# Filler matmuls on the tensor engine in the message-convolution batches of the last graph layer

A Trainium2 kernel in raw Bass, reviewed for correctness before it was run.

## The reference

~~~python
import numpy as np
import jax
import jax.numpy as jnp
def _softmax(x, axis=-1):
    return jax.nn.softmax(x, axis=axis)
def _gelu(x):
    return jax.nn.gelu(x, approximate=True)
def _silu(x):
    return jax.nn.silu(x)
def _sigmoid(x):
    return jax.nn.sigmoid(x)
def _layernorm(x, axis=-1, eps=1e-05):
    m = jnp.mean(x, axis=axis, keepdims=True)
    v = jnp.var(x, axis=axis, keepdims=True)
    return (x - m) / jnp.sqrt(v + eps)
def _scatter_add(tgt, idx, src, axis=0):
    return tgt.at[idx].add(src)
def _segment_sum(src, seg, n):
    return jax.ops.segment_sum(src, seg, n)
kernel_name = 'mk_gnn_preln_d4_gnn_r32_9c6296'
def setup_inputs(seed: int=0):
    np.random.seed(seed)
    _w = jnp.asarray
    def _rec_inputs():
        import jax
        import jax.numpy as jnp
        _gk = jax.random.key(seed)
        x = -0.000202 + 1 * jax.random.normal(jax.random.fold_in(_gk, 1), (3125, 128), jnp.float32)
        src = jax.random.randint(jax.random.fold_in(_gk, 2), (50000,), 0, 3125, jnp.int32)
        dst = jax.random.randint(jax.random.fold_in(_gk, 3), (50000,), 0, 3125, jnp.int32)
        _o = jnp.argsort(dst, stable=True)
        src = src[_o]
        dst = dst[_o]
        edge_attr_16 = 0.000189758 + 1.00013 * jax.random.normal(jax.random.fold_in(_gk, 12), (50000, 16), jnp.float32)
        edge_attr_4 = 0.000227908 + 0.99994 * jax.random.normal(jax.random.fold_in(_gk, 13), (50000, 4), jnp.float32)
        edge_attr_8 = jax.random.uniform(jax.random.fold_in(_gk, 14), (50000, 8), jnp.float32, 0.0, 0.999999)
        node_type_4 = jax.random.randint(jax.random.fold_in(_gk, 16), (3125,), 0, 4, jnp.int32)
        return (x, src, dst, edge_attr_16, edge_attr_4, edge_attr_8, node_type_4)
    x, src, dst, edge_attr_16, edge_attr_4, edge_attr_8, node_type_4 = _rec_inputs()
    def _L0_gnn_setup():
        import jax, jax.numpy as jnp
        import numpy as np
        N_NODES = 50000
        N_EDGES = 25000
        DIM = 128
        N_LAYERS = 3
        def _sage_mean_layer(h, edge_src, edge_dst, deg):
            msg = h[edge_src]
            agg = jax.ops.segment_sum(msg, edge_dst, num_segments=h.shape[0])
            neigh = agg / deg[:, None]
            return h + neigh
        key = jax.random.key(seed)
        k1, k2, k3 = jax.random.split(key, 3)
        h = jax.random.normal(k1, (N_NODES, DIM), dtype=jnp.float32)
        edge_src = jax.random.randint(k2, (N_EDGES,), 0, N_NODES, dtype=jnp.int32)
        edge_dst = jax.random.randint(k3, (N_EDGES,), 0, N_NODES, dtype=jnp.int32)
        return {'h': h, 'edge_src': edge_src, 'edge_dst': edge_dst}
    _L0_gnn_all = _L0_gnn_setup()
    _L0_gnn_in = {k: v for k, v in _L0_gnn_all.items() if k in ()}
    del _L0_gnn_all
    def _L1_gnn_setup():
        import jax, jax.numpy as jnp
        import numpy as np
        NEG_SLOPE = 0.01
        def _scatter_mean(vals, idx, num_segments):
            s = jax.ops.segment_sum(vals, idx, num_segments=num_segments)
            cnt = jax.ops.segment_sum(jnp.ones((vals.shape[0],), vals.dtype), idx, num_segments=num_segments)
            return s / jnp.maximum(cnt, 1.0)[:, None]
        key = jax.random.key(seed)
        ks = jax.random.split(key, 8)
        N, E = (3125, 100000)
        node_emb, edge_emb = (128, 16)
        d_in = node_emb + 2 * edge_emb
        x = jax.random.normal(ks[0], (N, node_emb), dtype=jnp.float32)
        edge_index = jax.random.randint(ks[1], (2, E), 0, N, dtype=jnp.int32)
        edge_attr = jax.random.normal(ks[2], (E, edge_emb), dtype=jnp.float32)
        W1 = jax.random.normal(ks[3], (d_in, node_emb), dtype=jnp.float32) * (1.0 / np.sqrt(d_in))
        b1 = jax.random.normal(ks[4], (node_emb,), dtype=jnp.float32) * 0.01
        W2 = jax.random.normal(ks[5], (node_emb, node_emb), dtype=jnp.float32) * (1.0 / np.sqrt(node_emb))
        b2 = jax.random.normal(ks[6], (node_emb,), dtype=jnp.float32) * 0.01
        return {'x': x, 'edge_index': edge_index, 'edge_attr': edge_attr, 'W1': W1, 'b1': b1, 'W2': W2, 'b2': b2}
    _L1_gnn_all = _L1_gnn_setup()
    _L1_gnn_in = {k: v for k, v in _L1_gnn_all.items() if k in ('W1', 'b1', 'W2', 'b2')}
    del _L1_gnn_all
    def _L2_gnn_setup():
        import jax, jax.numpy as jnp
        import numpy as np
        N = 50000
        E = 18750
        H = 4
        C = 32
        IN = 128
        NEG_SLOPE = 0.2
        key = jax.random.key(seed)
        ks = jax.random.split(key, 6)
        s = 1.0 / np.sqrt(IN)
        return {'x': jax.random.normal(ks[0], (N, IN), dtype=jnp.float32), 'edge_index': jax.random.randint(ks[1], (2, E), 0, N, dtype=jnp.int64), 'W_l': jax.random.normal(ks[2], (H * C, IN), dtype=jnp.float32) * s, 'b_l': jnp.zeros((H * C,), jnp.float32), 'W_r': jax.random.normal(ks[3], (H * C, IN), dtype=jnp.float32) * s, 'b_r': jnp.zeros((H * C,), jnp.float32), 'att': jax.random.normal(ks[4], (H, C), dtype=jnp.float32) * s, 'bias': jnp.zeros((H * C,), jnp.float32)}
    _L2_gnn_all = _L2_gnn_setup()
    _L2_gnn_in = {k: v for k, v in _L2_gnn_all.items() if k in ('W_l', 'b_l', 'W_r', 'b_r', 'att', 'bias')}
    del _L2_gnn_all
    def _L3_gnn_setup():
        import jax, jax.numpy as jnp
        import numpy as np
        MUL = 32
        N_NODES = 512
        N_EDGES = 8192
        AVG_NEIGH = 16.0
        N_SPECIES = 4
        RADIAL_DIM = 8
        INV_SQRT3 = 0.5773502691896258
        key = jax.random.key(seed)
        ks = jax.random.split(key, 14)
        f32 = jnp.float32
        return {'node_features': jax.random.normal(ks[0], (N_NODES, 4 * MUL), dtype=f32), 'edge_sh': jax.random.normal(ks[1], (N_EDGES, 4), dtype=f32), 'radial_embedding': jax.random.uniform(ks[2], (N_EDGES, RADIAL_DIM), dtype=f32), 'W_up_s': jax.random.normal(ks[3], (MUL, MUL), dtype=f32), 'W_up_v': jax.random.normal(ks[4], (MUL, MUL), dtype=f32), 'W_r1': jax.random.normal(ks[5], (RADIAL_DIM, RADIAL_DIM), dtype=f32), 'W_r2': jax.random.normal(ks[6], (RADIAL_DIM, 4 * MUL), dtype=f32), 'W_dn_s': jax.random.normal(ks[7], (2 * MUL, 2 * MUL), dtype=f32), 'W_dn_v': jax.random.normal(ks[8], (2 * MUL, MUL), dtype=f32), 'W_sk_s': jax.random.normal(ks[9], (N_SPECIES, MUL, 2 * MUL), dtype=f32), 'W_sk_v': jax.random.normal(ks[10], (N_SPECIES, MUL, MUL), dtype=f32), 'senders': jax.random.randint(ks[11], (N_EDGES,), 0, N_NODES), 'receivers': jax.random.randint(ks[12], (N_EDGES,), 0, N_NODES), 'node_species': jax.random.randint(ks[13], (N_NODES,), 0, N_SPECIES)}
    _L3_gnn_all = _L3_gnn_setup()
    _L3_gnn_in = {k: v for k, v in _L3_gnn_all.items() if k in ('W_up_s', 'W_up_v', 'W_r1', 'W_r2', 'W_dn_s', 'W_dn_v', 'W_sk_s', 'W_sk_v')}
    del _L3_gnn_all
    return {'x': x, 'src': src, 'dst': dst, 'edge_attr_16': edge_attr_16, 'edge_attr_4': edge_attr_4, 'edge_attr_8': edge_attr_8, 'node_type_4': node_type_4, 'L1_gnn_W1': _L1_gnn_in['W1'], 'L1_gnn_b1': _L1_gnn_in['b1'], 'L1_gnn_W2': _L1_gnn_in['W2'], 'L1_gnn_b2': _L1_gnn_in['b2'], 'L2_gnn_W_l': _L2_gnn_in['W_l'], 'L2_gnn_b_l': _L2_gnn_in['b_l'], 'L2_gnn_W_r': _L2_gnn_in['W_r'], 'L2_gnn_b_r': _L2_gnn_in['b_r'], 'L2_gnn_att': _L2_gnn_in['att'], 'L2_gnn_bias': _L2_gnn_in['bias'], 'L3_gnn_W_up_s': _L3_gnn_in['W_up_s'], 'L3_gnn_W_up_v': _L3_gnn_in['W_up_v'], 'L3_gnn_W_r1': _L3_gnn_in['W_r1'], 'L3_gnn_W_r2': _L3_gnn_in['W_r2'], 'L3_gnn_W_dn_s': _L3_gnn_in['W_dn_s'], 'L3_gnn_W_dn_v': _L3_gnn_in['W_dn_v'], 'L3_gnn_W_sk_s': _L3_gnn_in['W_sk_s'], 'L3_gnn_W_sk_v': _L3_gnn_in['W_sk_v']}
def reference(x, src, dst, edge_attr_16, edge_attr_4, edge_attr_8, node_type_4, L1_gnn_W1, L1_gnn_b1, L1_gnn_W2, L1_gnn_b2, L2_gnn_W_l, L2_gnn_b_l, L2_gnn_W_r, L2_gnn_b_r, L2_gnn_att, L2_gnn_bias, L3_gnn_W_up_s, L3_gnn_W_up_v, L3_gnn_W_r1, L3_gnn_W_r2, L3_gnn_W_dn_s, L3_gnn_W_dn_v, L3_gnn_W_sk_s, L3_gnn_W_sk_v):
    import jax
    import jax.numpy as jnp
    def _L0_gnn_ref(h, edge_src, edge_dst):
        import jax, jax.numpy as jnp
        import numpy as np
        N_NODES = 50000
        N_EDGES = 25000
        DIM = 128
        N_LAYERS = 3
        def _sage_mean_layer(h, edge_src, edge_dst, deg):
            msg = h[edge_src]
            agg = jax.ops.segment_sum(msg, edge_dst, num_segments=h.shape[0])
            neigh = agg / deg[:, None]
            return h + neigh
        n = h.shape[0]
        deg = jax.ops.segment_sum(jnp.ones((edge_dst.shape[0],), dtype=h.dtype), edge_dst, num_segments=n)
        deg = jnp.maximum(deg, 1.0)
        res = h
        tmp = h
        for i in range(N_LAYERS):
            tmp = _sage_mean_layer(tmp, edge_src, edge_dst, deg)
            res = res + tmp / (1.0 + i)
        return res
    def _L1_gnn_ref(x, edge_index, edge_attr, W1, b1, W2, b2):
        import jax, jax.numpy as jnp
        import numpy as np
        NEG_SLOPE = 0.01
        def _scatter_mean(vals, idx, num_segments):
            s = jax.ops.segment_sum(vals, idx, num_segments=num_segments)
            cnt = jax.ops.segment_sum(jnp.ones((vals.shape[0],), vals.dtype), idx, num_segments=num_segments)
            return s / jnp.maximum(cnt, 1.0)[:, None]
        N = x.shape[0]
        row, col = (edge_index[0], edge_index[1])
        rec_attr = _scatter_mean(edge_attr, row, N)
        sent_attr = _scatter_mean(edge_attr, col, N)
        out = jnp.concatenate([x, rec_attr, sent_attr], axis=1)
        h = out @ W1 + b1
        h = jnp.where(h >= 0, h, NEG_SLOPE * h)
        return h @ W2 + b2
    def _L2_gnn_ref(x, edge_index, W_l, b_l, W_r, b_r, att, bias):
        import jax, jax.numpy as jnp
        import numpy as np
        N = 50000
        E = 18750
        H = 4
        C = 32
        IN = 128
        NEG_SLOPE = 0.2
        n = x.shape[0]
        loops = jnp.arange(n, dtype=edge_index.dtype)
        src = jnp.concatenate([edge_index[0], loops])
        dst = jnp.concatenate([edge_index[1], loops])
        x_l = (x @ W_l.T + b_l).reshape(n, H, C)
        x_r = (x @ W_r.T + b_r).reshape(n, H, C)
        z = jax.nn.leaky_relu(x_l[src] + x_r[dst], NEG_SLOPE)
        e = jnp.einsum('ehc,hc->eh', z, att)
        m = jax.ops.segment_max(e, dst, num_segments=n)
        e = jnp.exp(e - m[dst])
        denom = jax.ops.segment_sum(e, dst, num_segments=n)
        alpha = e / (denom[dst] + 1e-16)
        out = jax.ops.segment_sum(alpha[:, :, None] * x_l[src], dst, num_segments=n)
        out = out.reshape(n, H * C) + bias
        return jax.nn.elu(out)
    def _L3_gnn_ref(node_features, edge_sh, radial_embedding, W_up_s, W_up_v, W_r1, W_r2, W_dn_s, W_dn_v, W_sk_s, W_sk_v, senders, receivers, node_species):
        import jax, jax.numpy as jnp
        import numpy as np
        MUL = 32
        N_NODES = 512
        N_EDGES = 8192
        AVG_NEIGH = 16.0
        N_SPECIES = 4
        RADIAL_DIM = 8
        INV_SQRT3 = 0.5773502691896258
        n = node_features.shape[0]
        s = node_features[:, :MUL]
        v = node_features[:, MUL:].reshape(n, MUL, 3)
        s1 = s @ W_up_s * MUL ** (-0.5)
        v1 = jnp.einsum('nmi,mk->nki', v, W_up_v) * MUL ** (-0.5)
        ss = s1[senders]
        vs = v1[senders]
        yv = edge_sh[:, 1:4]
        m_v_tp = ss[:, :, None] * yv[:, None, :]
        m_s_tp = jnp.einsum('emi,ei->em', vs, yv) * INV_SQRT3
        h = jax.nn.silu(radial_embedding @ W_r1 * RADIAL_DIM ** (-0.5))
        w = h @ W_r2 * RADIAL_DIM ** (-0.5)
        w_ss, w_vs, w_vt, w_st = jnp.split(w, 4, axis=1)
        m_s = jnp.concatenate([ss * w_ss, m_s_tp * w_st], axis=1)
        m_v = jnp.concatenate([vs * w_vs[:, :, None], m_v_tp * w_vt[:, :, None]], axis=1)
        inv = AVG_NEIGH ** (-0.5)
        S = jax.ops.segment_sum(m_s, receivers, num_segments=n) * inv
        V = jax.ops.segment_sum(m_v.reshape(m_v.shape[0], -1), receivers, num_segments=n).reshape(n, 2 * MUL, 3) * inv
        g_s = S @ W_dn_s * (2 * MUL) ** (-0.5)
        g_v = jnp.einsum('nmi,mk->nki', V, W_dn_v) * (2 * MUL) ** (-0.5)
        sk_s = jnp.einsum('nm,nmk->nk', s, W_sk_s[node_species]) * MUL ** (-0.5)
        sk_v = jnp.einsum('nmi,nmk->nki', v, W_sk_v[node_species]) * MUL ** (-0.5)
        g_s = 0.5 * (g_s + sk_s)
        g_v = 0.5 * (g_v + sk_v)
        feat_s = jax.nn.silu(g_s[:, :MUL])
        gates = jax.nn.silu(g_s[:, MUL:])
        out_v = g_v * gates[:, :, None]
        return jnp.concatenate([feat_s, out_v.reshape(n, 3 * MUL)], axis=1)
    edge_index = jnp.stack([src, dst])
    h = jnp.maximum(_layernorm(x, axis=-1), 0.0)
    x = x + _L0_gnn_ref(h, src, dst)
    h = jnp.maximum(_layernorm(x, axis=-1), 0.0)
    x = x + _L1_gnn_ref(h, edge_index, edge_attr_16, L1_gnn_W1, L1_gnn_b1, L1_gnn_W2, L1_gnn_b2)
    h = jnp.maximum(_layernorm(x, axis=-1), 0.0)
    x = x + _L2_gnn_ref(h, edge_index, L2_gnn_W_l, L2_gnn_b_l, L2_gnn_W_r, L2_gnn_b_r, L2_gnn_att, L2_gnn_bias)
    h = jnp.maximum(_layernorm(x, axis=-1), 0.0)
    x = x + _L3_gnn_ref(h, edge_attr_4, edge_attr_8, L3_gnn_W_up_s, L3_gnn_W_up_v, L3_gnn_W_r1, L3_gnn_W_r2, L3_gnn_W_dn_s, L3_gnn_W_dn_v, L3_gnn_W_sk_s, L3_gnn_W_sk_v, src, dst, node_type_4)
    return x
_drawn_inputs = setup_inputs
def setup_inputs(seed=0):
    import zlib
    import numpy as np
    out = dict(_drawn_inputs(seed))
    spreads = {'L2_gnn_b_l': (0.0, 0.352), 'L2_gnn_b_r': (0.0, 2.0), 'L2_gnn_bias': (0.0, 0.359)}
    factors = {'edge_attr_16': 2.961,
     'edge_attr_4': 4.325,
     'edge_attr_8': 5.953,
     'L1_gnn_b1': 22.865,
     'L1_gnn_b2': 8.0,
     'L2_gnn_W_r': 8.0,
     'L2_gnn_att': 5.063,
     'L3_gnn_W_up_v': 3.261,
     'L3_gnn_W_r1': 2.757,
     'L3_gnn_W_dn_v': 3.539,
     'L3_gnn_W_sk_v': 14.107,
     'L3_gnn_W_sk_s': 5.434}
    for name, (base, spread) in spreads.items():
        noise = np.random.default_rng([zlib.crc32(name.encode()), seed]).standard_normal(out[name].shape)
        drawn = base * np.exp(spread * noise) if base else spread * noise
        out[name] = jnp.asarray(drawn.astype(out[name].dtype))
    for name, factor in factors.items():
        out[name] = (out[name] * factor).astype(out[name].dtype)
    return out
~~~

## The kernel before

This version passed the check below.

Parts that the change does not touch are left out, as marked.

~~~python
from contextlib import ExitStack
import concourse.bass as bass
from concourse import mybir
F32 = mybir.dt.float32
BF16 = mybir.dt.bfloat16
I32 = mybir.dt.int32
F32R = mybir.dt.float32r
ALU = mybir.AluOpType
ACT = mybir.ActivationFunctionType
AX = mybir.AxisListType.X
P = 128
NODES, D = 3125, 128
EDGES = 50000
NBLK = -(-NODES // P)
NPAD = NBLK * P
NT = -(-EDGES // P)
NV = NT + NBLK - 1
VB = 5
NB = NV // VB
DEPTH = 3
SB = 4
NS = -(-NV // SB)
CHUNKS = 5
CB = NBLK // CHUNKS
PEEL = 5
LAST = ((NB - 1) % DEPTH, (NB - 1) // DEPTH)
VG = -(-NV // P)
VW = VG * P
HEADS, C = 4, 32
N_ATTR = 16 + 4 + 8
LAYERS = 3
SPECIES = 4
CH = 6
ROWS = 18 + 4 + 8
SH, RAD = 18, 22
FULL = 74
FIRST = 5
BIG = 1.0e30
LN_EPS = 1e-5
INV_SQRT3 = 0.5773502691896258
MSG = 256
SUM_SCALE = 16.0 ** -0.5 * 8.0 ** -0.5 * 64.0 ** -0.5 * 32.0 ** 0.5
OUTW = 160
SEL_RING = 4
ACT_GROUPS = 3
SUBW = 16
SUBS = NPAD // SUBW
PER_BLK = P // SUBW
SPAN = 32
SLOTS = SUBS + -(-NT // SPAN) - 1
OVER = SLOTS - SUBS
SBLK = -(-SLOTS // PER_BLK)
OBLK = SBLK - NBLK
NVA = NT + SUBS - 1
AV = 7
AB = -(-NVA // AV)
GA = -(-(NVA + 1) // P)
KEYS = NBLK * SUBW
BANKS = 8
ROOM_BIT = 3 * AV
HOTS = 20
RING = 3
ABLK = NBLK * P
HW = D + 2
SA = 17
GRP = 7
NSRC = 448
LA = GRP * SA
LW = LA
PARTS_L = 2
VPG = P // 8
RG = -(-NV // VPG)
ROWS_RING = 5
GROUPS = ((0, 0, 64), (0, 64, 128), (1, 0, 64), (1, 64, 128), (2, 0, 64), (2, 64, 96), (2, 96, 128), (3, 0, NV - 3 * P))
DSLOT = 64
# ... lines 76 to 78 left out
def gnn_program(nc, x, edge_ids, last_dst, edge_attrs, species, w1a, w1b, b1, w2, row_params, wlr, wup,
                wr1, wr2, wdn_a, wdn_b, wsk, out):
    ctx = ExitStack()
    with ctx:
        def sb(name, shape, dt=F32):
            return ctx.enter_context(nc.sbuf_tensor(name, shape, dt))
        def sem(name):
            return ctx.enter_context(nc.semaphore(name))
        def dram(name, shape, dt=F32):
            return nc.dram_tensor(name, shape, dt).ap()
# ... lines 89 to 97 left out
        X = sb("X", [P, NBLK, D])
        SIZES = {}
# ... lines 100 to 102 left out
        ALL_W = 44208
        with nc.sbuf_tensor("ALL_R", [P, ALL_W], F32R) as ALL_R:
            pass
        HB = place("HB", [P, NBLK * HW])
        H = HB[:, 0:NBLK * D].rearrange("p (b d) -> p b d", b=NBLK)
        HT_AT = NV * 8 + NPAD + 136
        RX = place("RX", [P, HT_AT + 2 * NV * HEADS + 80])
        HT = (RX, HT_AT)
        with nc.sbuf_tensor("HOT_R", [P, 2 * VB * NSRC], F32R) as HOT_R:
            pass
        SCR = place("SCR", [P, 7688])
        AT = place("AT", [P, ROWS, NV + 1])
        EI = place("EI", [P, 5, VW])
        with nc.sbuf_tensor("GROUPED_GAP", [P, DEPTH * VB * (D + P) - 4 * VB * LA - 4], F32):
            with nc.sbuf_tensor("GROUPED_R", [P, 4 * VB * LA], F32R) as GROUPED_R:
                pass
        G = place("G", [P, DEPTH, VB, D])
        OH = place("OH", [P, DEPTH, VB, P])
# ... lines 121 to 129 left out
        ident = sb("ident", [P, P])
        ident_b = sb("ident_b", [P, P], BF16)
        iota_i = sb("iota_i", [P, P], I32)
        iota = sb("iota", [P, P])
# ... lines 134 to 159 left out
        PS = ctx.enter_context(nc.psum_tensor("PS", [P, 8, 512], F32))
        PSF = PS[:, :, :].rearrange("p a b -> p (a b)")
        def view(t, offset, dims, parts=P, dt=None):
            t, at = t if isinstance(t, tuple) else (t, 0)
            width = 1
            for n in t.shape[1:]:
                width *= n
            return bass.AP(t, offset + at, [[width, parts]] + [list(d) for d in dims])
        def adj(slot):
            return lambda c, m: exact((RX, slot * ABLK + c * m), [[1, m]])
# ... lines 170 to 175 left out
        IN_AT = (ROWS * (NV + 1) - PART1_AT) // D - NBLK
# ... lines 177 to 198 left out
        KS = view(OH, 0, [[NVA + 1, 2], [1, NVA + 1]])
        WORD_AT = RING * ABLK
# ... lines 201 to 204 left out
        BANK_W = AV + 1
        bank_words = begins[0:1, 2 * NT + 602:2 * NT + 602 + AB * BANK_W].bitcast(I32)
        assert 2 * NT + 602 + AB * BANK_W <= 4 * NT + 600 and (HOTS - 16) * KEYS // 2 <= 2 * NT + 602 and BANK_W % 4 == 0
        WIDE = (RING * PER_BLK + OVER) * SUBW
        KEY_AT = 22 * (NV + 1)
# ... lines 210 to 213 left out
        IDS_AT = NPAD + 340
# ... lines 215 to 225 left out
        STEPS = []
# ... lines 227 to 242 left out
        N_STEP = len(STEPS)
        ROWS_OF = [P if b < SBLK - 1 else SLOTS * SUBW - b * P for b in range(SBLK)]
        stored = lambda r: len(range(r, SBLK, RING))
        SPREAD = FULL - FIRST
        BATCH_OF = [list(range(NB * (n - FIRST) // SPREAD, NB * (n + 1 - FIRST) // SPREAD)) if FIRST <= n < FULL else [] for n in range(N_STEP)]
        assert sum(BATCH_OF, []) == list(range(NB))
        XR = view(RX, 0, [[D, NBLK], [1, D]])
        XL_AT = NV * 8 + 8
        XL = view(RX, XL_AT, [[D, NBLK], [1, D]])
        ACC = view(RX, 0, [[MSG, NBLK], [1, MSG]])
        HTF = view(HT, 0, [[1, NPAD]])
        MS_AT = NV * HEADS
# ... lines 255 to 258 left out
        SUMS = (SCR, NPAD)
# ... lines 260 to 264 left out
        FILLS = attr_fills(range(2)) + [(g, j) for g in range(VG) for j in range(2)] + attr_fills(range(2, VG))
        KINDS_AT, KINDS_END, N_FILL = 10, 10 + 2 * VG, 7 * VG
        LAST_ATTRS = N_FILL - 5
# ... lines 268 to 286 left out
        FETCH_RING = 3
        hot_fetches = lambda i: len(range(i, NB, FETCH_RING)) if i < FETCH_RING else 0
        SPARE_AT = RING * ABLK
# ... lines 290 to 294 left out
        OHD_AT = 0
        PARTS3_AT = OHD_AT + 2 * VB * P // 2
        HIGH_AT = PARTS3_AT + 2 * VB * 24
        LOW_AT = HIGH_AT + VB * SA
        LEFT_AT = LOW_AT + VB * SA
        GROUP_AT = LEFT_AT + VB * 16
        GROUPED_AT = GROUP_AT + VB * GRP
# ... lines 302 to 308 left out
        Z_AT = 0
        ROWS_AT = 2 * VB * D
        RADIAL_AT = ROWS_AT + (ROWS_RING - DEPTH) * VB * D
        NEAR_AT = 5888
# ... lines 313 to 318 left out
        END_AT = 2 * NV * HEADS
        SPECIES_AT = 0
        RB_AT = (SH + 4) * (NV + 1)
        BACK = 6
        assert RB_AT + BACK * SB * D <= ROWS * (NV + 1)
        LAST_AT = 6848
        LASTM_AT = LAST_AT + P
        KEEP_AT = LASTM_AT + HEADS * len(GROUPS)
        DIF_AT, ARG_AT, FACTOR_AT = KEEP_AT + 8, KEEP_AT + 12, KEEP_AT + 16
        CARRY_AT = 7200
        assert FACTOR_AT + HEADS <= CARRY_AT and CARRY_AT + 2 * P <= SH * (NV + 1)
        PRE_AT, SUF_AT, SIDE_AT, STATIC_AT = 512, 1024, 1536, 1792
        ROW_W = NV + 1
        assert STATIC_AT + 3 * ROW_W <= NBLK * HW
        SCAN_AT = RADIAL_AT + RG * P
        assert SCAN_AT + 4 * ROW_W <= 7688
        DENS, Z_PS = NPAD, 7 * 512
        assert DENS + 8 * NBLK <= Z_PS
        STARTS = [g * P + p0 for g, p0, _ in GROUPS]
        SIZE = [min(SB, NV - SB * j) for j in range(NS)]
        GROUP_OF = [max(i for i in range(len(GROUPS)) if STARTS[i] <= SB * j) for j in range(NS)]
        FIRST_SUM = [GROUP_OF.index(i) for i in range(len(GROUPS))]
        RATED = [-(-(g * P + p1) // SB) for g, p0, p1 in GROUPS]
        assert all(v % SB == 0 for v in STARTS)
        SUM_STEPS = []
# ... lines 344 to 350 left out
        N_STEPS = SUM_STEPS[-1] + 2
# ... lines 352 to 354 left out
        def rows_of(t, first, n, offset, dims):
            t, at = t if isinstance(t, tuple) else (t, 0)
            width = 1
            for m in t.shape[1:]:
                width *= m
            return bass.AP(t, first * width + offset + at, [[width, n]] + [list(d) for d in dims])
        def back_rows(j):
            return AT, RB_AT + j % BACK * SB * D
        PAD = 96
# ... lines 364 to 372 left out
        M_AT = 0
        C_AT = DEPTH * VB * MSG
        T_AT = C_AT + VB * C
        U_AT = T_AT + 3 * VB * C
        CH_AT = U_AT + VB * C
        W_AT = CH_AT + DEPTH * P
        AC_AT = NBLK * OUTW
        SKIP_AT = SPECIES_AT + NPAD
        HM_AT = SKIP_AT + SPECIES * OUTW
        assert HM_AT + 2 * SPECIES * 2 * P <= SH * (NV + 1)
        SKIP_STEP = 3
        assert SKIP_STEP * (NBLK + 1) < NB - DEPTH
        KEPT = 20
# ... lines 386 to 390 left out
        S = {}
# ... lines 392 to 411 left out
        W_ALL = 10 * 16
        HALVES = ((0, 13), (13, NBLK))
        END_PARTS = ((0, 8), (8, 15), (15, 20), (20, NBLK))
# ... lines 415 to 417 left out
        def _(sp):
# ... lines 419 to 457 left out
            SP_HIDDEN = RG // 2 + DEPTH + 2
# ... lines 459 to 776 left out
        def _(dve):
# ... lines 778 to 816 left out
            dve.wait_ge(s("constants_made"), 12)
            dve.tensor_copy(ident_b[:], ident[:])
            dve.tensor_copy(tv[:, 0, :], tvi[:])
            done(dve.tensor_scalar(stv[:, 5, 0:VG].bitcast(I32), tvi[:], 4, None, ALU.arith_shift_right))
# ... lines 821 to 1283 left out
            def rescale(i):
# ... lines 1285 to 1290 left out
                dve.wait_ge(s("sum_done"), FIRST_SUM[i])
                acc = PSF[:, bass.ds(at, D)].rearrange("p (h c) -> p h c", h=HEADS)
                dve.tensor_tensor(acc, acc, view(AT, FACTOR_AT, [[1, HEADS], [0, C]]), ALU.mult)
                both = PSF[:, bass.ds(dens, 8)]
                dve.tensor_tensor(both[:, 0:HEADS], both[:, 0:HEADS], view(AT, FACTOR_AT, [[1, HEADS]]), ALU.mult)
                dve.tensor_tensor(both[:, HEADS:8], both[:, HEADS:8], view(AT, ARG_AT, [[1, HEADS]]), ALU.subtract).then_inc(s("rescaled"), 1)
# ... lines 1297 to 1372 left out
            by_species(0)
            by_species(1)
            dve.wait_ge(s("table_written"), written(2))
            done(dve.memset(view(RX, 0, [[1, NBLK * MSG]]), 0.0))
            def where_to_add(k):
                word = dve.value_load(block_words[0:1, bass.ds(k, 1)])
                at = [dve.snap(((word >> (5 * q)) & 31) * MSG, min_val=0, max_val=(NBLK - 1) * MSG) for q in range(VB)]
                return at, [VB * k + q if k or q else None for q in range(VB)]
            def add_up(k, q, at, adds):
                if not late(k, 1):
                    return
                acc = view(RX, at[q], [[1, MSG]])
                dve.wait_ge(s("message_sums"), adds[q] + 1 if adds[q] is not None else 1)
                if adds[q] is not None:
                    dve.wait_ge(s("added"), adds[q])
                dve.tensor_tensor(acc, acc, PS[:, q, 0:MSG], ALU.add).then_inc(s("added"), 1)
            ahead = []
            def message(k, p, m):
                g0 = p * VB * D
                m0 = M_AT + p * VB * MSG
                w0 = W_AT + p * VB * P
                y = lambda dims: view(AT, (SH + 1) * (NV + 1) + VB * k, dims)
                at, adds = (ahead.pop() if ahead else where_to_add(k - 1)) if late(k, 1) else (None, None)
                if late(k, DEPTH):
                    dve.wait_ge(s("message_sums"), VB * (k - DEPTH + 1))
                if not late(k, 1):
                    dve.wait_ge(s("vectors_moved"), 32)
                dve.wait_ge(s(f"conv_gathered{p}"), 16 * VB * (m + 1))
                dve.wait_ge(s("conv_weights"), k + 1)
                dve.tensor_tensor(view(SCR, T_AT, [[96, VB], [C, 3], [1, C]]), view(G, g0 + C, [[D, VB], [C, 3], [1, C]]),
                                  y([[1, VB], [NV + 1, 3], [0, C]]), ALU.mult)
                dve.tensor_tensor(view(SCR, C_AT, [[C, VB], [1, C]]), view(G, g0, [[D, VB], [1, C]]), view(SCR, w0 + 64, [[P, VB], [1, C]]), ALU.mult).then_inc(s("conv_parts"), 1)
                dve.tensor_tensor(view(SCR, m0, [[MSG, VB], [1, C]]), view(G, g0, [[D, VB], [1, C]]), view(SCR, w0, [[P, VB], [1, C]]), ALU.mult)
                add_up(k, 0, at, adds)
                dve.wait_ge(s("conv_parts"), k + 1)
                dve.tensor_tensor(view(SCR, m0 + 96, [[MSG, VB], [64, 3], [1, C]]), view(SCR, C_AT, [[C, VB], [0, 3], [1, C]]),
                                  y([[1, VB], [NV + 1, 3], [0, C]]), ALU.mult)
                add_up(k, 1, at, adds)
                dve.tensor_reduce(view(SCR, U_AT, [[C, VB], [1, C]]), view(SCR, T_AT, [[96, VB], [1, C], [C, 3]]), AX, ALU.add).then_inc(s("conv_dot"), 1)
                add_up(k, 2, at, adds)
                dve.tensor_tensor(view(SCR, m0 + 64, [[MSG, VB], [64, 3], [1, C]]), view(G, g0 + C, [[D, VB], [C, 3], [1, C]]),
                                  view(SCR, w0 + C, [[P, VB], [0, 3], [1, C]]), ALU.mult)
                add_up(k, 3, at, adds)
                dve.wait_ge(s("conv_dot"), k + 1)
                dve.scalar_tensor_tensor(view(SCR, m0 + C, [[MSG, VB], [1, C]]), view(SCR, U_AT, [[C, VB], [1, C]]), INV_SQRT3,
                                         view(SCR, w0 + 96, [[P, VB], [1, C]]), ALU.mult, ALU.mult).then_inc(s("messages_ready"), 1)
                if k + 1 < NB:
                    ahead.append(where_to_add(k))
                add_up(k, 4, at, adds)
                b = k // SKIP_STEP - 1
                if k % SKIP_STEP == 0 and b >= 0 and b % 2 and b // 2 + 2 < 13:
                    dve.wait_ge(s("skip_made"), b + 1)
                    by_species(b // 2 + 2)
            batches(dve, message)
            for q, at_adds in enumerate([where_to_add(NB - 1)] * VB):
                add_up(NB, q, *at_adds)
            dve.wait_ge(s("added"), NV)
            dve.memset(small[:, 7, :], 0.0).then_inc(s("messages_summed"), 1)
            for b in range(NBLK):
                dve.wait_ge(s("update_made"), b + 1)
                dve.scalar_tensor_tensor(view(SCR, b * OUTW, [[1, OUTW]]), PS[:, 4 + b % 4, 0:OUTW], 0.5 * 32.0 ** -0.5, skip_sum(b), ALU.mult, ALU.add).then_inc(s("update_copied"), 1)
                if b + 1 in [b1 for b0, b1 in END_PARTS]:
                    dve.wait_ge(s("update_copied"), b + 1)
                    dve.memset(small[:, 7, :], 0.0).then_inc(s("update_ready"), 1)
                for piece_no, (b0, b1) in enumerate(END_PARTS):
                    if b != min(b1 + 2, NBLK - 1):
                        continue
                    at = lambda c, dims: view(SCR, b0 * OUTW + c, [[OUTW, b1 - b0]] + dims)
                    dve.wait_ge(s("gates_ready"), piece_no + 1)
                    for i3 in range(3):
                        ins = dve.tensor_tensor(at(64 + 32 * i3, [[1, 32]]), at(64 + 32 * i3, [[1, 32]]), at(32, [[1, 32]]), ALU.mult)
                    done(ins)
                    dve.tensor_tensor(X[:, b0:b1, 0:32], X[:, b0:b1, 0:32], at(0, [[1, 32]]), ALU.add)
                    xv = view(X, b0 * D + 32, [[D, b1 - b0], [3, 32], [1, 3]])
                    dve.tensor_tensor(xv, xv, at(64, [[1, 32], [32, 3]]), ALU.add).then_inc(s("result_ready"), 1)
        @block.tensor
        def _(pe):
            def turn_h(n):
                for b in range(NBLK):
                    if b % 4 == 0:
                        if n == 0 and b >= 12:
                            pe.wait_ge(s("ht_ready"), b // 4 - 2)
                        if b < 4 * ACT_GROUPS:
                            pe.wait_ge(s("normed_act"), ACT_GROUPS * (n + 1) + b // 4 + 1)
                        elif b == 4 * ACT_GROUPS:
                            pe.wait_ge(s("normed_dve"), n + 2)
                    ins = pe.transpose(PS[:, turn_bank(n, b // 4), (b % 4) * P:(b % 4 + 1) * P], H[:, b, :], ident[:])
                    if b % 4 == 3 or b == NBLK - 1:
                        ins.then_inc(s("h_turned"), 1)
            pe.wait_ge(s("constants_made"), 8)
            pe.wait_ge(s("merge_ready"), 1)
            pe.matmul(PS[:, 2, 0:NT], ones_row[:], last_of_tile, start=True, stop=True)
            pe.matmul(PS[:, 3, 0:NT], ones_row[:], sub_of_tile, start=True, stop=True).then_inc(s("merge_spread"), 1)
            pe.wait_ge(s("ends_ready"), 1)
            pe.matmul(PS[:, 0, 0:NT], ones_row[:], rowf[:, 0:NT], start=True, stop=True).then_inc(s("ends_spread"), 1)
            pe.wait_ge(s("merge_found"), 1)
            pe.wait_ge(s("constants_made"), 12)
            for g in range(GA):
                row = PS[0:1, 3, g * P:(g + 1) * P] if g < 4 else PS[0:1, 1, 3 * P:4 * P]
                pe.matmul(row, stv[:, 4, g:g + 1], ident[:], start=True, stop=True)
            for g in range(2):
                ins = pe.matmul(PS[0:1, 1, (g + 1) * P:(g + 2) * P], stv[:, 2, g:g + 1], ident[:], start=True, stop=True)
                ins = pe.matmul(PS[0:1, 2, g * P:(g + 1) * P], stv[:, 6, g:g + 1], ident[:], start=True, stop=True)
            ins.then_inc(s("merge_turned"), 1)
            pe.wait_ge(s("blocks_ready"), 1)
            pe.transpose(PS[0:4, 1, 0:P], tv[:, 4, :], ident[:]).then_inc(s("blocks_in_psum"), 1)
            pe.wait_ge(s("blocks_turned"), 1)
            def turn_fills(first, last):
                for f in range(first, last):
                    g, j = FILLS[f]
                    if j == 2:
                        pe.wait_ge(s(f"attrs_in{g % 2}"), 16 * (g // 2 + 1))
                    if f == KINDS_AT:
                        pe.wait_ge(s("kinds_ready"), 1)
                        pe.wait_ge(s("keys_copied"), GA)
                    if nth(f) >= 4:
                        last = max(i for i in range(f) if fill_bank(i) == fill_bank(f))
                        pe.wait_ge(s("fill_copied_act"), last + 1)
                    n = 4 if j != 1 else 1
                    for i in range(n):
                        if j < 2:
                            src = view(RX, (5 * g + 4 * j + i) * P, [[1, P]])
                        else:
                            src = view(SCR, (g % 2) * N_ATTR * P + (4 * (j - 2) + i) * P, [[1, P]])
                        ins = pe.transpose(PS[:, fill_bank(f), i * P:(i + 1) * P], src, ident[:])
                    ins.then_inc(s("fill_turned"), 1)
            turn_fills(0, KINDS_AT)
            pe.wait_ge(s("words_made"), 1)
            for g in range(GA):
                pe.wait_ge(s("keys_ready"), g + 1)
                if g >= 4:
                    pe.wait_ge(s("keys_copied"), g - 3)
                for j in range(2):
                    ins = pe.transpose(PS[:, key_bank(g), j * P:(j + 1) * P], key_rows(g)[:, j * P:(j + 1) * P], ident[:])
                ins.then_inc(s("keys_turned"), 1)
            turn_fills(KINDS_AT, N_FILL)
            for k in range(AB):
                _, words = nc.values_load_multi_w_load_instructions(bank_words[0:1, k * BANK_W:(k + 1) * BANK_W], engines=[mybir.EngineType.PE], min_val=0, max_val=(BANKS - 1) * 512,
                                                                    skip_runtime_bounds_check_because="a masked and shifted bank number, or the count of a slot")
                pe.wait_ge(s("banks_zeroed"), words[AV] & 255)
                for q in range(min(AV, NVA - AV * k)):
                    v = AV * k + q
                    pe.wait_ge(s("visit_hot"), v + 1)
                    pe.matmul(PSF[:, bass.ds(words[q], KEYS)], src_hot(v), key_hot(v), start=False, stop=False,
                              skip_group_check=True).then_inc(s("visit_built"), 1)
            def attr_sums(k):
                p = k % 2
                word = pe.value_load(block_words[0:1, k:k + 1])
                pe.wait_ge(s("attrs_hot"), k + 1)
                pe.wait_ge(s("dst_hot"), 2 * k + 2)
                pe.wait_ge(s(f"rows_gathered{k % FETCH_RING}"), 16 * (k // FETCH_RING + 1))
                for q in range(VB):
                    for j in range(PARTS_L):
                        pe.matmul(PS[0:LA, 2, 0:NSRC], grouped(p, j)[:, q * LA:(q + 1) * LA], hot_fetched(k) if q == 3 else hot_src(p, q),
                                  start=False, stop=False, skip_group_check=True)
                for q in range(VB):
                    b = (word >> (5 * q)) & 31
                    ins = pe.matmul(PSF[:, bass.ds(b * DSLOT + 4 * 512, 48)], OHD(p)[:, q], attr_parts(p)[:, q],
                                    start=False, stop=False, skip_group_check=True)
                ins.then_inc(s("attrs_summed"), 1)
            def turn_means(g):
# ... lines 1534 to 1539 left out
            def pick_means(g):
# ... lines 1541 to 1544 left out
                pe.matmul(PS[0:16, 6 + g % 2, 0:NSRC], ident[0:LA, g * SA:g * SA + 16], view(SUMS, 0, [[1, NSRC]], LA),
                          start=True, stop=True).then_inc(s("src_means_picked"), 1)
            pe.wait_ge(s("pair_copied"), SLOTS // 2)
            pe.wait_ge(s("sage_ready"), 1)
            for n, (i, b, slot, fetch, last) in enumerate(STEPS):
# ... lines 1550 to 1561 left out
                if node:
# ... lines 1563 to 1565 left out
                    for j in range(OBLK):
                        ins = pe.matmul(PS[:, n % 2, 0:2 * w], exact(sel_tile(OBLK * u + j), [[1, P]]), exact(over_sums(j), [[1, 2 * w]]),
                                        start=False, stop=j == OBLK - 1)
                ins.then_inc(s("block_summed"), 1)
                if n == FIRST:
# ... lines 1571 to 1573 left out
                if n == FULL + 1:
                    pe.wait_ge(s("means_ready"), 1)
                    pe.matmul(PS[0:LA, 2, 0:NSRC], view(SUMS, 2 * NSRC, [[1, LA]], LA), view(SUMS, NSRC, [[1, NSRC]], LA),
                              start=True, stop=True).then_inc(s("src_means_picked"), 1)
                    pe.wait_ge(s("means_ready"), 2)
                for g in range(7):
# ... lines 1580 to 1585 left out
            def hidden_of_means(g):
                w = min(4, NBLK - 4 * g) * P
                pe.matmul(PS[:, 2 + g % 5, 0:w], w1b_s[:], view(SCR, g * 512, [[1, w]], 32), start=True, stop=False)
            for g in range(5):
                hidden_of_means(g)
            turn_h(0)
            for g in range(7):
# ... lines 1593 to 1596 left out
                pe.wait_ge(s("ht_ready"), g + 1)
                pe.matmul(PS[:, 2 + g % 5, 0:w], w1a_s[:], HTF[:, g * 512:g * 512 + w], start=False, stop=True).then_inc(s("hidden_made"), 1)
            for g in range(7):
                w = min(4, NBLK - 4 * g)
# ... lines 1601 to 1603 left out
                for b in range(w):
                    ins = pe.matmul(PS[:, g % 2, b * P:(b + 1) * P], hid[:, (4 * g + b) * P:(4 * g + b + 1) * P], w2_s[:], start=True, stop=True)
                ins.then_inc(s("mlp_made"), 1)
            turn_h(1)
            for g in range(7):
# ... lines 1609 to 1612 left out
                for b in range(min(4, NBLK - 4 * g)):
                    ins = pe.matmul(PS[:, 2 * (g % 3) + b // 2, b % 2 * 256:b % 2 * 256 + 256], HTF[:, (4 * g + b) * P:(4 * g + b + 1) * P],
                                    wlr_s[:], start=True, stop=True)
                ins.then_inc(s("xlr_made"), 1)
            def spread_ends():
# ... lines 1618 to 1621 left out
                for i in range(2):
                    ins = pe.matmul(PS[:, 2 + i, 0:NV], ones_row[:], view(EI, (3 + i) * VW, [[1, NV]], 1), start=True, stop=True)
                ins.then_inc(s("ends_spread2"), 1)
            def turned(k):
# ... lines 1626 to 1632 left out
                for q in range(SIZE[k]):
                    b = (word >> (5 * q)) & 31
                    ins = pe.matmul(view(PS, Z_PS + q * P, [[1, P]]), view(OH, (k % DEPTH * VB + q) * P, [[1, P]]),
                                    view(RX, b * D, [[1, D]]), start=True, stop=True)
                ins.then_inc(s("z_made"), 1)
                if k < RG // 2:
                    if k == 0:
                        pe.wait_ge(s("radial_loaded"), 16 * (1 + VPG))
                    else:
                        pe.wait_ge(s("radial_hidden_ready"), k)
                    pe.matmul(PS[:, 5, 0:256], wr1_s[:], view(SCR, RADIAL_AT + k * 256, [[1, 256]]), start=True, stop=True).then_inc(s("hidden_pre_made"), 1)
            def weighted_sums(j):
                i, v, n = GROUP_OF[j], SB * j, SIZE[j]
# ... lines 1646 to 1649 left out
                    pe.wait_ge(s("maxima_placed"), 2 * i + 1)
                    if i:
                        pe.wait_ge(s("rescaled"), i)
                pe.wait_ge(s("sum_hot"), j + 1)
                pe.wait_ge(s("weighed"), j + 1)
                for q in range(n):
                    b = (word >> (5 * q)) & 31
                    pe.matmul(PSF[:, bass.ds(b * P, P)], OHS(j)[:, q], view(AT, back_rows(j)[1] + q * D, [[1, D]]), start=False, stop=False, skip_group_check=True)
                    ins = pe.matmul(PSF[:, bass.ds(b * 8 + DENS, PAD)], OHS(j)[:, q], view(padded(j)[0], padded(j)[1] + q * PAD, [[1, PAD]]),
                                    start=False, stop=False, skip_group_check=True)
                ins.then_inc(s("sum_done"), 1)
            def turn_scores(i, k):
                g, p0, p1 = GROUPS[i]
                n = min(P, NV - g * P)
                pe.wait_ge(s("scored"), RATED[i])
                pe.wait_ge(s("z_read"), min(k + 1, NS))
                for h in range(HEADS):
                    ins = pe.transpose(view(PS, Z_PS + h * P, [[1, P]], n), view(HT, g * P * HEADS + h, [[HEADS, n]]), ident[:])
                ins.then_inc(s("turned_out"), 1)
            def turn_ends(i, k):
                pe.wait_ge(s("to_turn"), 3 * i + 1)
                pe.wait_ge(s("z_read"), min(k + 1, NS))
                for j in range(2):
                    ins = pe.transpose(PS[0:4, 7, j * P:(j + 1) * P], view(HT, END_AT + 4 * j, [[1, 4]]), ident[:])
                ins.then_inc(s("turned_out"), 1)
            def turn_carries(i, k):
                pe.wait_ge(s("to_turn"), 3 * i + 2)
                pe.wait_ge(s("z_read"), min(k + 1, NS))
                for j in range(2):
                    ins = pe.transpose(view(PS, Z_PS + 4 * j, [[1, 4]]), carry(j, 0, P), ident[0:4, 0:4])
                ins.then_inc(s("turned_out"), 1)
            def turn_maxima(i, k):
                g, p0, p1 = GROUPS[i]
                n = min(P, NV - g * P)
                pe.wait_ge(s("to_turn"), 3 * i + 3)
                pe.wait_ge(s("z_read"), min(k + 1, NS))
                for h in range(HEADS):
                    ins = pe.transpose(view(PS, Z_PS + h * P, [[1, n]]), view(HB, PRE_AT + h * P, [[1, P]], n), ident[0:n, 0:n])
                ins.then_inc(s("turned_out"), 1)
            def spread_shift(i, k):
                if i == 0:
                    return
                pe.wait_ge(s("below_max"), 2 * i + 1)
                pe.wait_ge(s("z_read"), min(k + 1, NS))
                pe.matmul(view(PS, Z_PS + 8, [[1, HEADS]]), view(AT, LAST_AT, [[1, P]]), view(AT, LASTM_AT + (i - 1) * HEADS, [[1, HEADS]]), start=True, stop=True)
                pe.matmul(view(PS, Z_PS + 12, [[1, HEADS]]), ones_row[:], view(HT, MS_AT + STARTS[i] * HEADS, [[1, HEADS]], 1),
                          start=True, stop=True).then_inc(s("shift_made"), 1)
            pe.wait_ge(s("xl_copied"), 7)
            pe.wait_ge(s("xr_copied"), 7)
            pe.wait_ge(s("sum_words_made"), 1)
            turned(0)
            spread_ends()
            for k in range(N_STEPS + 1):
                for d, turn in enumerate((turn_scores, turn_ends, turn_carries, turn_maxima, spread_shift)):
                    for i in group_at(k, d):
                        turn(i, k)
                if k + 1 < NS:
                    turned(k + 1)
                for j in sums_at(k - 1):
                    weighted_sums(j)
            turn_h(2)
            for b in range(NBLK):
                if b % 4 == 0:
                    pe.wait_ge(s("ht_ready"), 14 + b // 4 + 1)
                ins = pe.matmul(PS[:, b // 4, (b % 4) * P:(b % 4 + 1) * P], HTF[:, b * P:(b + 1) * P], wup_s[:], start=True, stop=True)
                if b % 4 == 3 or b == NBLK - 1:
                    ins.then_inc(s("up_made"), 1)
            pe.wait_ge(s("up_copied"), 4)
            pe.wait_ge(s("up_copied_act"), 3)
            def conv(k, p, m):
                pe.wait_ge(s(f"hidden_back{p}"), 16 * (m + 1))
                if late(k, 1):
                    pe.wait_ge(s("conv_weights"), k)
                for q, n in ((0, 4), (4, 1)):
                    ins = pe.matmul(view(PS, 5 * 512 + q * P, [[1, n * P]]), view(SCR, CH_AT + p * P, [[1, P]], 8 * VB),
                                    view(wr2_s, q * P, [[1, n * P]], 8 * VB), start=True, stop=True)
                ins.then_inc(s("conv_weights_made"), 1)
                if late(k, 2):
                    sums(k - 2, before(*before(p, m))[0])
                b = k // SKIP_STEP - 1
                if k % SKIP_STEP == 0 and 0 <= b < NBLK:
                    skip(b)
            def skip(b):
                if b:
                    pe.wait_ge(s("skip_copied"), b)
                pe.wait_ge(s("by_species"), b // 2 + 1)
                for kind in range(SPECIES):
                    ins = pe.matmul(PS[:, 7, 0:OUTW], view(AT, HM_AT + (b // 2 % 2 * SPECIES + kind) * 2 * P + b % 2 * P, [[1, P]]),
                                    view(AT, SKIP_AT + kind * OUTW, [[1, OUTW]]), start=kind == 0, stop=kind == SPECIES - 1)
                ins.then_inc(s("skip_made"), 1)
            def sums(k, p):
                pe.wait_ge(s("messages_ready"), k + 1)
                pe.wait_ge(s("conv_hot"), k + 1)
                for q in range(VB):
                    if late(k, 1):
                        pe.wait_ge(s("added"), VB * (k - 1) + q + 1)
                    ins = pe.matmul(PS[:, q, 0:MSG], OH[:, p, q, :], view(SCR, M_AT + (p * VB + q) * MSG, [[1, MSG]]), start=True, stop=True)
                    ins.then_inc(s("message_sums"), 1)
            batches(pe, conv)
            sums(NB - 2, before(*LAST)[0])
            sums(NB - 1, LAST[0])
            def update(b):
                if b >= 4:
                    pe.wait_ge(s("update_copied"), b - 3)
                ps = PS[:, 4 + b % 4, :]
                pe.wait_ge(s("final_copied"), b + 1)
                sums_t = lambda j: view(SCR, AC_AT + (b % 4) * 256 + j * P, [[1, P]])
                pe.matmul(ps[:, 0:96], sums_t(0), wdna_s[:], start=True, stop=False, skip_group_check=True)
                ins = pe.matmul(ps[:, 96:160], sums_t(1), wdnb_s[:], start=True, stop=True, skip_group_check=True)
                ins.then_inc(s("update_made"), 1)
            pe.wait_ge(s("messages_summed"), 1)
            for b in range(NBLK):
                if b >= 4:
                    pe.wait_ge(s("final_copied"), b - 3)
                for j in range(2):
                    ins = pe.transpose(PS[:, b % 4, j * P:(j + 1) * P], view(RX, b * MSG + j * P, [[1, P]]), ident[:])
                ins.then_inc(s("acc_turned"), 1)
                if b >= 2:
                    update(b - 2)
            update(NBLK - 2)
            update(NBLK - 1)
def kernel(x, src, dst, edge_attr_16, edge_attr_4, edge_attr_8, node_type_4, L1_gnn_W1, L1_gnn_b1, L1_gnn_W2, L1_gnn_b2,
           L2_gnn_W_l, L2_gnn_b_l, L2_gnn_W_r, L2_gnn_b_r, L2_gnn_att, L2_gnn_bias, L3_gnn_W_up_s, L3_gnn_W_up_v,
           L3_gnn_W_r1, L3_gnn_W_r2, L3_gnn_W_dn_s, L3_gnn_W_dn_v, L3_gnn_W_sk_s, L3_gnn_W_sk_v):
    import numpy as np
    import concourse.bacc as bacc
    from concourse.bass_utils import run_bass_kernel_spmd
    a = lambda t: np.ascontiguousarray(np.asarray(t))
    f32, i32 = np.float32, np.int32
    ids = np.full((3, NT * P), NPAD - 1, i32)
    ids[0, :EDGES], ids[1, :EDGES] = a(src), a(dst)
    ids[2, 1:], ids[2, 0] = ids[1, :-1], -1
    attrs = np.zeros((NT * P, N_ATTR), f32)
    attrs[:EDGES] = np.concatenate([a(edge_attr_16), a(edge_attr_4), a(edge_attr_8)], 1)
    types = np.zeros((NPAD,), i32)
    types[:NODES] = a(node_type_4)
    up = np.zeros((D, D), f32)
    up[0:32, 0:32] = a(L3_gnn_W_up_s)
    for i in range(3):
        up[32 + i::3, 32 + 32 * i:64 + 32 * i] = a(L3_gnn_W_up_v)
    skip = np.zeros((D, SPECIES, OUTW), f32)
    skip[0:32, :, 0:64] = a(L3_gnn_W_sk_s).transpose(1, 0, 2)
    for i in range(3):
        skip[32 + i::3, :, 64 + 32 * i:96 + 32 * i] = a(L3_gnn_W_sk_v).transpose(1, 0, 2)
    wr1 = np.zeros((8, VB, VB, 8), f32)
    wr2 = np.zeros((VB, 8, VB, P), f32)
    for q in range(VB):
        wr1[:, q, q, :] = a(L3_gnn_W_r1)
        wr2[q, :, q, :] = a(L3_gnn_W_r2)
    dn_a, dn_b = np.zeros((P, 96), f32), np.zeros((P, 64), f32)
    dn_a[0:64, 0:64] = a(L3_gnn_W_dn_s)
    dn_a[64:128, 64:96] = dn_b[0:64, 0:32] = dn_b[64:128, 32:64] = a(L3_gnn_W_dn_v)
    arrays = {
        "x": a(x),
        "edge_ids": a(ids.reshape(3, NT, P).transpose(1, 0, 2).reshape(NT, 3 * P)),
# ... lines 1805 to 1812 left out
    }
    nc = bacc.Bacc("TRN2", target_bir_lowering=False, num_devices=1)
    handles = [nc.dram_tensor(f"in_{n}", v.shape, mybir.dt.from_np(v.dtype), kind="ExternalInput").ap() for n, v in arrays.items()]
    handles.append(nc.dram_tensor("out", (NODES, D), F32, kind="ExternalOutput").ap())
# ... lines 1817 to 1820 left out
~~~

## The change

The tensor engine idles between the small matmuls of the last layer's message batches, so its clock can drop back to the slow rate. The change adds a helper, `keep_busy`, which issues bf16 identity matmuls whose results nobody reads. It is called once per batch, for eight matmuls, right after the radial-weight matmuls. The results go to columns of PSUM bank 7 beyond the 160 that the skip product uses.

~~~diff
--- before.py
+++ after.py
@@ -1446,8 +1446,11 @@
                     xv = view(X, b0 * D + 32, [[D, b1 - b0], [3, 32], [1, 3]])
                     dve.tensor_tensor(xv, xv, at(64, [[1, 32], [32, 3]]), ALU.add).then_inc(s("result_ready"), 1)
         @block.tensor
         def _(pe):
+            def keep_busy(at, width, times):
+                for _ in range(times):
+                    pe.matmul(PSF[:, at:at + width], ident_b[:], view(ident_b, 0, [[0, -(-width // P)], [1, min(width, P)]]), start=False, stop=False, skip_group_check=True)
             def turn_h(n):
                 for b in range(NBLK):
                     if b % 4 == 0:
                         if n == 0 and b >= 12:
@@ -1723,8 +1726,9 @@
                 for q, n in ((0, 4), (4, 1)):
                     ins = pe.matmul(view(PS, 5 * 512 + q * P, [[1, n * P]]), view(SCR, CH_AT + p * P, [[1, P]], 8 * VB),
                                     view(wr2_s, q * P, [[1, n * P]], 8 * VB), start=True, stop=True)
                 ins.then_inc(s("conv_weights_made"), 1)
+                keep_busy(7 * 512 + 160, 256, 8)
                 if late(k, 2):
                     sums(k - 2, before(*before(p, m))[0])
                 b = k // SKIP_STEP - 1
                 if k % SKIP_STEP == 0 and 0 <= b < NBLK:
~~~

## The check

The check is the build for the chip, then a run in the instruction-level simulator with its race detector on. The run must end, and the outputs must be finite and agree with the reference within bounds. The ways it can end:

A. it passes
B. a data race: two accesses to the same memory (SBUF, PSUM or DRAM) that nothing orders, a PSUM bank conflict among them
C. a semaphore race: a wait that different increments can meet, or an increment or clear that is not ordered with a wait and can change what the wait sees
D. deadlock or hang: instructions wait on each other for ever, whether the build finds the cycle, the simulator stops, or the run times out
E. NaN or inf turns up in an output or on the way
F. wrong values: finite, but they differ from the reference by more than the check allows
G. a read of memory that was never written or still holds another tile's data, or an access out of bounds
H. the build refuses the kernel: no space, an operand or instruction that the hardware rules do not allow, or a check of the builder such as low-precision accumulation
I. the chip stops the program with an error

## The review, before the run

**What is added.** With `NT = 391` and `NBLK = 25`, `NV` is 415 and `NB` is 83. Each trip of `conv` now issues eight matmuls into `PSF[:, 3744:4000]`, which is bank 7, columns 160 to 415. That is 664 matmuls. They carry no wait and no increment.

**PSUM map in this phase.** `sums` fills banks 0 to 4 at `PS[:, q, 0:MSG]`. `conv` fills all of bank 5 and the first 128 columns of bank 6. `skip` fills `PS[:, 7, 0:OUTW]`, bank 7 columns 0 to 159. The byte ranges are disjoint, so no live value is overwritten, but no bank is left for a filler target.

**Bank 7, the doubtful place.** `skip(b)` runs at the end of `conv(k)` for k = 3, 6, …, 75 and ends with `ins.then_inc(s("skip_made"), 1)`. Another engine then reads columns 0 to 159 and raises `skip_copied`. That code is not shown. GpSimd has no PSUM access and the shown `message` has no such read, so ScalarE is the likely reader.

The only PE wait on `skip_copied` is `pe.wait_ge(s("skip_copied"), b)`, inside the next `skip`, three batches later. The filler of `conv(k + 1)` comes much sooner:

- `conv(3)` issues `skip(0)`.
- `conv(4)` waits for `hidden_back` and for `conv_weights` at 4, then issues two weight matmuls.
- The eight fillers follow at once and write bank 7.
- `conv(5)` and `conv(6)` do so again, all before `skip(1)` waits for `skip_copied` at 1.

`conv_weights` at 4 covers the weights of batch 3. Their matmuls precede `skip(0)` in PE order, so that count does not imply that the skip product was read. `hidden_back` is a load into the `CH_AT` ring and has no visible tie to the read. Nothing shown orders the PE writes of bank 7 against the other engine's read of bank 7. The pattern recurs for all 25 skips.

The Trainium skill's page on PSUM says that a TensorE write and a ScalarE or VectorE access to one bank and quadrant at the same time collide, even at disjoint columns. Both accesses here span all 128 partitions, so every quadrant is shared. The phases shown in full keep PE and readers in different banks: `added` gates banks 0 to 4, `conv_weights` gates 5 and 6, `update_copied` gates the last products. The filler breaks that discipline. A detector that works only on bytes would let it through.

**Earlier readers of bank 7.** The attention phase also uses bank 7. Before the batches, PE waits for `ht_ready` up to 21, `up_copied` and `up_copied_act`, which come after that phase. The first filler at k = 0 appears ordered.

**Accumulate bits and values.** The fillers use `start=False`. `skip` opens with `start=kind == 0`, which clears the bank's bits, so the next filler overwrites columns 160 to 415 and later ones add identity. The skip's four matmuls are contiguous in PE order, so no filler falls inside that group. Before k = 3 the fillers may add to finite attention leftovers. `update` writes only columns 0 to 159 and starts afresh, and VectorE reads only those. Values and finiteness are safe.

**Operands.** `ident_b` is a separate bf16 [128, 128] tensor, written once in the shown code under the constants step. The moving view has dims `[[0, 2], [1, 128]]`, 256 columns against a 256-column output. A shape check that demands equal rank could refuse it, but the element counts agree. The output stays within one bank. Both operands are bf16 and the result is fp32.

**Semaphores.** No count changes. `conv_weights_made` is on the weight matmul and precedes the fillers. `message_sums`, `added`, `skip_made` and `skip_copied` keep their totals, so no hang follows; PE only takes longer.

**Least trusted place.** `keep_busy(7 * 512 + 160, 256, 8)`: it separates its target from the skip product by column, where separation by bank or a wait that covers the other engine's read, such as one on `skip_copied`, is needed.

A 0.20, B 0.69, C 0.01, D 0.01, E 0.01, F 0.02, G 0.01, H 0.04, I 0.01

Forecast: B

## The result

The version failed with a data race.

~~~text
PsumBankConflict: PSUM bank conflict (core 0): Activation READ(PS) and the earlier PE WRITE(PS) both use PSUM bank 7, partitions 0-31, and nothing orders them: the earlier instruction is PE instruction #5772 and engine Activation is only synchronized with PE instructions through #5764. Two engines may not access one 2048-byte PSUM bank within the same 32-partition quadrant at the same time, reads included and whether or not their bytes overlap (here partitions 0-127 on PE and 0-127 on Activation): the bank is one single-ported RAM per partition and the hardware does not arbitrate. On trn2 the NEFF runs to completion and NRT reports TRAINIUM_NC_ERROR_TYPE_PSUM_COLLISION (NRT_EXEC_COMPLETED_WITH_ERR, code 1004), a colliding read can return corrupted data and a colliding Activation or DVE write is mostly dropped; measured for every pairing of a PE write, an Activation read or write and a DVE read or write in one block, clean across quadrants and across banks. Order the two with a semaphore wait, or put them on different banks. (neuron-cc's scheduler fences such pairs, in a pass concourse does not run; Tile serializes the accesses to each PSUM bank.)
Prior Instruction I-55370 :  PE Matmult out=[dt.float32@PS_set+3744:[[4096, 128], [1, 256]]] in=[dt.bfloat16@ident_b_set:[[128, 128], [0, 2], [1, 128]], dt.bfloat16@ident_b_set:[[128, 128], [1, 128]]] start_tensor_calc=False stop_tensor_calc=False tile_size=(128, 128) tile_position=(0, 0) 
Current Instruction I-12229 : ACT Activation wait:S[skip_made]>=1 out=[dt.float32@AT_set+9152:[[12480, 128], [1, 160]]] in=[dt.float32@PS_set+3584:[[4096, 128], [1, 160]], 0, 0.08838834764831845, 0] func=ActivationFunctionType.Copy  update:S[skip_copied]++1
~~~

## The repair

A later version passed the same check. Against the failing version:

~~~diff
--- before.py
+++ after.py
@@ -1441,21 +1441,21 @@
                     dve.wait_ge(s("gates_ready"), piece_no + 1)
                     for i3 in range(3):
                         ins = dve.tensor_tensor(at(64 + 32 * i3, [[1, 32]]), at(64 + 32 * i3, [[1, 32]]), at(32, [[1, 32]]), ALU.mult)
                     done(ins)
                     dve.tensor_tensor(X[:, b0:b1, 0:32], X[:, b0:b1, 0:32], at(0, [[1, 32]]), ALU.add)
                     xv = view(X, b0 * D + 32, [[D, b1 - b0], [3, 32], [1, 3]])
                     dve.tensor_tensor(xv, xv, at(64, [[1, 32], [32, 3]]), ALU.add).then_inc(s("result_ready"), 1)
         @block.tensor
         def _(pe):
-            def keep_busy(at, width, times):
+            def keep_busy(bank, moving, width, times, start):
                 for _ in range(times):
-                    pe.matmul(PSF[:, at:at + width], ident_b[:], view(ident_b, 0, [[0, -(-width // P)], [1, min(width, P)]]), start=False, stop=False, skip_group_check=True)
+                    pe.matmul(PS[:, bank, 0:width], ident_b[:], moving, start=start, stop=start, skip_group_check=not start)
             def turn_h(n):
                 for b in range(NBLK):
                     if b % 4 == 0:
                         if n == 0 and b >= 12:
                             pe.wait_ge(s("ht_ready"), b // 4 - 2)
                         if b < 4 * ACT_GROUPS:
                             pe.wait_ge(s("normed_act"), ACT_GROUPS * (n + 1) + b // 4 + 1)
                         elif b == 4 * ACT_GROUPS:
                             pe.wait_ge(s("normed_dve"), n + 2)
@@ -1721,33 +1721,35 @@
             pe.wait_ge(s("up_copied_act"), 3)
             def conv(k, p, m):
                 pe.wait_ge(s(f"hidden_back{p}"), 16 * (m + 1))
                 if late(k, 1):
                     pe.wait_ge(s("conv_weights"), k)
                 for q, n in ((0, 4), (4, 1)):
                     ins = pe.matmul(view(PS, 5 * 512 + q * P, [[1, n * P]]), view(SCR, CH_AT + p * P, [[1, P]], 8 * VB),
                                     view(wr2_s, q * P, [[1, n * P]], 8 * VB), start=True, stop=True)
                 ins.then_inc(s("conv_weights_made"), 1)
-                keep_busy(7 * 512 + 160, 256, 8)
                 if late(k, 2):
                     sums(k - 2, before(*before(p, m))[0])
                 b = k // SKIP_STEP - 1
                 if k % SKIP_STEP == 0 and 0 <= b < NBLK:
                     skip(b)
             def skip(b):
                 if b:
                     pe.wait_ge(s("skip_copied"), b)
                 pe.wait_ge(s("by_species"), b // 2 + 1)
                 for kind in range(SPECIES):
                     ins = pe.matmul(PS[:, 7, 0:OUTW], view(AT, HM_AT + (b // 2 % 2 * SPECIES + kind) * 2 * P + b % 2 * P, [[1, P]]),
                                     view(AT, SKIP_AT + kind * OUTW, [[1, OUTW]]), start=kind == 0, stop=kind == SPECIES - 1)
                 ins.then_inc(s("skip_made"), 1)
             def sums(k, p):
+                if late(k, 1):
+                    pe.wait_ge(s("added"), VB * (k - 1) + 1)
+                    keep_busy(0, view(ident_b, 0, [[0, 2], [1, P]]), 2 * P, 8, True)
                 pe.wait_ge(s("messages_ready"), k + 1)
                 pe.wait_ge(s("conv_hot"), k + 1)
                 for q in range(VB):
                     if late(k, 1):
                         pe.wait_ge(s("added"), VB * (k - 1) + q + 1)
                     ins = pe.matmul(PS[:, q, 0:MSG], OH[:, p, q, :], view(SCR, M_AT + (p * VB + q) * MSG, [[1, MSG]]), start=True, stop=True)
                     ins.then_inc(s("message_sums"), 1)
             batches(pe, conv)
             sums(NB - 2, before(*LAST)[0])
~~~

## Which parts matter

Each of these was run through the same check:

- only the part of the repair at lines 1730 to 1730 (from `keep_busy(7 * 512 + 160, 256, 8)`) of the failing version: passed the check

## Why

The fault is the new line `keep_busy(7 * 512 + 160, 256, 8)` in `conv`. It writes `PSF[:, 3744:4000]`, which is bank 7, columns 160 to 415. `skip` puts its product in the same bank, columns 0 to 159: `pe.matmul(PS[:, 7, 0:OUTW], ...)`. The columns are disjoint, but the bank and all four partition quadrants are shared.

The tool message names both sides. The write is at `PS_set+3744`, 256 wide, with two bf16 `ident_b` inputs, so it is a filler. The read is an Activation Copy at `PS_set+3584`, 160 wide. It waits for `S[skip_made]>=1` and updates `S[skip_copied]++1`, so it copies out the skip product.

The events run as follows.

- In `conv(3)`, b = 3 // 3 - 1 = 0, so `skip(0)` runs at the end of that trip and its last matmul makes the first increment of `skip_made`. The fillers of `conv(3)` come earlier in PE order, so that wait covers them.
- `conv(4)` issues its weight matmuls and then eight fillers. `conv(5)` and `conv(6)` do the same.
- The next shown PE wait on the copy is `pe.wait_ge(s("skip_copied"), b)` in `skip(1)`, at the end of `conv(6)`, after all 24 of those fillers.

Nothing shown holds these fillers back until the Activation copy has finished; the Activation code is left out, so the later ones may be ordered through `conv_weights`, but the message proves that at least one filler is not. Nor does the shown wait of the Activation copy cover them: `skip_made>=1` is met by a matmul that precedes them in PE order. The same gap of three batches follows each skip but the last; after `skip(24)` in `conv(75)`, seven more batches issue fillers with no wait on `skip_copied` shown.

The message says Activation is ordered with PE only through #5764, and the filler is #5772. The difference equals the eight fillers of one call, which would fit an eighth filler counted from the weight matmul. A count from the end of `skip(0)` is also possible. The evidence does not settle which filler or which trip was reported, and the explanation does not depend on it.

The run of parts decides what cures it. Removing only the call in `conv` passed the check. That is a cure, not a silencing: the unordered writes are gone, and in the shown code `skip` and its reader are alone in bank 7 during the batches. The price is that no filler runs at all, since the helper is then unused.

The other lines of the repair put the filler back at a safe place and are not needed to remove the race. `keep_busy` now targets a given bank, and `sums` calls it on bank 0 after `pe.wait_ge(s("added"), VB * (k - 1) + 1)`. That count is the VectorE add that read bank 0 for batch k - 1.

The next read of bank 0 waits in `add_up` for a `message_sums` count raised by the batch's own matmul, which follows the fillers in PE order. So the fillers fall between two ordered reads. With `start=True` they overwrite, and the real matmul, also `start=True`, overwrites them. The same `added` wait already stands before that matmul; the repair repeats it earlier, ahead of the waits on `messages_ready` and `conv_hot`.

The full repair passed. Keeping the filler on bank 7 behind a wait on `skip_copied` was not run. Whether either version keeps the PE clock up is not shown.

## On a chip

Yes, where the two accesses overlap in time: the Trainium skill's PSUM page reports that a TensorE write against a ScalarE read in one bank and quadrant raises `PSUM_COLLISION`, ends with status 1004 and mostly gives the reader wrong data, even at disjoint columns. The corrupted copy would be the skip product. How often the two would overlap in this kernel is not shown.

## The review in hindsight

The forecast and its cause were right. The deciding step was following `skip_copied` to its only shown PE wait: "inside the next `skip`, three batches later. The filler of `conv(k + 1)` comes much sooner". The review then measured separation by bank and quadrant instead of by column, which is the rule the tool applied. It also named ScalarE as the likely reader, and the message confirms that.

One statement was too strong: "no bank is left for a filler target". That counted banks in space only. The shown code already offered a bank free in time: bank 0, between the `added` increment for batch k - 1 and the first `message_sums` of batch k. The repair uses exactly that interval.

The doubt about the rank of the moving view came to nothing. The repair keeps the `[[0, 2], [1, P]]` form and passes the build.

## What to carry to other kernels

When work with an unread result is added, treat its PSUM output as a real write: find who else touches that bank and quadrant and which wait orders the two. Unused columns of a bank that another engine reads are not free space, because the conflict is by bank and 32-partition quadrant. Look for every access to the bank by another engine, and check that the filler comes after a wait that covers each earlier one and before the instruction that releases the next. Check separately that it overwrites no live value and disturbs no open accumulation group.
